# A change to a kernel

A Trainium2 kernel in raw Bass. Each change is traced through the code before it is run; then its result is given, and at the end why.

## The inputs

From the reference program:

~~~python
kernel_name = 'mk_adaln_d1_jaxref_r4_2e6611'
~~~

The reference program's inputs, by name, type and shape:

~~~text
L0_attn_x: float32 [16, 512, 256]
L0_attn_qkv_w: float32 [768, 256]
L0_attn_qkv_b: float32 [768]
L0_attn_proj_w: float32 [256, 256]
L0_attn_proj_b: float32 [256]
L0_ffn_gate_kernel: float32 [256, 16]
L0_ffn_gate_bias: float32 [16]
L0_ffn_w_gate: float32 [16, 256, 128]
L0_ffn_w_up: float32 [16, 256, 128]
L0_ffn_w_down: float32 [16, 128, 256]
L0_ffn_sw_gate: float32 [256, 256]
L0_ffn_sw_up: float32 [256, 256]
L0_ffn_sw_down: float32 [256, 256]
L0_c: float32 [16, 256]
L0_wmod: float32 [256, 1536]
~~~

## The kernel

This version passes the check below. Parts that the changes do not touch are left out, as marked.

~~~python
from contextlib import ExitStack
import numpy as np
import concourse.bass as bass
from concourse import mybir
F32 = mybir.dt.float32
F32R = mybir.dt.float32r
BF16 = mybir.dt.bfloat16
ALU = mybir.AluOpType
ACT = mybir.ActivationFunctionType
AX = mybir.AxisListType
P = 128
NB, N, C = 16, 512, 256
H, HD = 16, 16
HALF = HD // 2
E, M = 16, 128
SLOTS = E + 2
TT = N // P
CT = C // P
Q4 = H // 4
LN_EPS = 1e-5
TOPK_EPS = 1e-20
ROUTE_SCALE = 2.5
GATE_MIN = 0.25
SM_SCALE = float(HD) ** -0.5
CONST_DMAS = 11
SENTINEL = -3.0e38
Q_PART = (0, 0, 1, 1, 0, 2)
K_PART = (0, 1, 0, 1, 2, 0)
GROUPS = len(Q_PART)
ROWS = GROUPS * HD
SHIFT_ROWS = 2
SA, CA, GA, GPB, SB, CB, GB = range(0, 14, 2)
MODS = 14
PAIRS = H * TT // 2
RING = PAIRS + 2
TILES = H * TT
GRP = TILES // 4
LN_STEPS = 3 * TT + 1
ROPE_STEPS = 12
PART_STEPS = 8
NORM_AT = (0, 3, 7, 10)
NORM_STEPS = 14
RT_STEPS = 32
STACK_DMAS = 2 * 2 * GROUPS
SHARED = SLOTS - E
MAX_SLOTS = range(1, 8)
EXP_GROUPS = {8: 4, 9: 3, 10: 3, 11: 3, 12: 3}
FOLDED = 3
FOLD_SLOTS = MAX_SLOTS[:-1]
ROWS_SLOT = MAX_SLOTS[-1] + 1
FOLD_STEPS = 5
LOAD_X = 3
LN1_STATS, LN1_ROWS, LN1_TURN, LN1_SPLIT = 9, 10, 11, 12
TAIL = 13
VW = HD + 1
def build(nc, x, cT, wmod, wqkv, qkb, vb, pw, pb, gk, gb, wffn, cosT, sinT, ident_in, tri_in, out):
    ctx = ExitStack()
    with ctx:
        def sb(name, shape, dt=F32):
            return ctx.enter_context(nc.sbuf_tensor(name, shape, dt))
        def sem(name):
            return ctx.enter_context(nc.semaphore(name))
# ... lines 63 to 71 left out
        ident = sb("ident", [P, P])
# ... lines 73 to 88 left out
        both = sb("both", [P, N])
        nrm = sb("nrm", [P, N])
# ... lines 91 to 108 left out
        cd = nc.dram_tensor("combine_rows", [E, N], F32, kind="Internal").ap()
        S4 = ctx.enter_context(nc.psum_tensor("S4", [P, 4, N], F32))
        S = [S4[:, i, :] for i in range(4)]
        G = ctx.enter_context(nc.psum_tensor("G", [P, N], F32))
        U = ctx.enter_context(nc.psum_tensor("U", [P, N], F32))
        Y = [ctx.enter_context(nc.psum_tensor(f"Y{i}", [P, N], F32)) for i in range(2)]
        O = S[3]
# ... lines 116 to 128 left out
        def cut(*shape):
            n = int(np.prod(shape))
            v = scratch[:, at[0]:at[0] + n]
            at[0] += n
            names = "abc"[:len(shape)]
            return v.rearrange(f"p ({' '.join(names)}) -> p {' '.join(names)}",
                               **dict(zip(names[1:], shape[1:]))) if len(shape) > 1 else v
# ... lines 136 to 142 left out
        comb = cut(TT, E)
# ... lines 144 to 148 left out
        def upper(ap):
            return ap.bitcast(BF16)[:, 1::2]
# ... lines 151 to 169 left out
        s_vb = sem("s_vb")
# ... lines 171 to 174 left out
        s_smx = sem("s_smx")
        s_ra = sem("s_ra")
        s_rd = sem("s_rd")
        s_fo = sem("s_fo")
# ... lines 179 to 192 left out
        s_ce = sem("s_ce")
        s_cdw = sem("s_cdw")
        s_cb = [sem(f"s_cb{i}") for i in range(3)]
        cb_uses = [len(range(i, E, 3)) for i in range(3)]
        s_g, s_u = sem("s_g"), sem("s_u")
        s_th = sem("s_th")
# ... lines 199 to 206 left out
        s_x2 = sem("s_x2")
        def later(b):
            return not isinstance(b, int) or b > 0
        x_t = x.rearrange("b (t p) c -> b p t c", p=P)
        out_t = out.rearrange("b (t p) c -> b p t c", p=P)
        ring_of, folded = {}, {}
        start = 0
        for e in MAX_SLOTS:
            rows = 0 if e == MAX_SLOTS[4] else None
            if e in FOLD_SLOTS:
                own = [("pair", start), ("rows", rows) if rows is not None else ("pair", start + 1)]
                start += sum(kind == "pair" for kind, _ in own)
                folded[e] = [("pair", start + j) for j in range(FOLDED)]
                start += FOLDED
                ring_of[e] = [own[0], folded[e][0], own[1]] + folded[e][1:]
            else:
                ring_of[e] = [("pair", k) for k in range(start, PAIRS)]
        ring_of[ROWS_SLOT] = [("rows", 1)]
        ring = [item for items in ring_of.values() for item in items]
        ring_at = {item: i for i, item in enumerate(ring)}
        assert len(ring) == RING and len(ring_at) == RING
        by_act = [any(item in pairs for pairs in folded.values()) for item in ring]
        nth = [by_act[:i + 1].count(by_act[i]) for i in range(RING)]
        ring_act, ring_dve = by_act.count(True), by_act.count(False)
        steps_of_folds = FOLD_STEPS * len(FOLD_SLOTS)
        def maxima_of(e):
            own = [item for item in ring_of[e] if item not in folded.get(e, [])]
            own.insert(2 if e in folded else len(own), ("fold", e - 1))
            return [item for item in own if item[0] != "fold" or item[1] in folded]
        half_done = {}
        for e in MAX_SLOTS:
            for item in maxima_of(e):
                pairs = [k for _, k in folded[item[1]]] if item[0] == "fold" else [item[1]] * (item[0] == "pair")
                for k in pairs:
                    half_done[k // (PAIRS // 2)] = item
        groups_of = {}
        start = 0
        for e, groups in EXP_GROUPS.items():
            groups_of[e] = list(range(start, start + groups))
            start += groups
        assert start == GRP
        rows_slot = [next(e for e in ring_of if ("rows", k) in ring_of[e]) for k in range(2)]
        block = ctx.enter_context(nc.Block())
        @block.sync
        def _(sp):
            def load_cb(f, x):
                if x < 3:
                    last = max(k for k in range(E) if k % 3 == x)
                    if later(f):
                        sp.wait_ge(s_fp, 2 * SLOTS * (f - 1) + 2 * (SHARED + last) + 1)
                else:
                    sp.wait_ge(s_fp, 2 * SLOTS * f + 2 * (SHARED + x - 3) + 1)
                sp.dma_start(cb[:, x % 3, :], cd[x, :].partition_broadcast(P)).then_inc(s_cb[x % 3], 16)
            def shift_rows(b, half):
                sp.wait_ge(s_rd, ring_dve * b + nth[ring_at[("rows", half)]])
                for part in range(SHIFT_ROWS):
                    dst = qs[ROWS + part:ROWS + part + 1, half * 8:half * 8 + 8, :] \
                        .rearrange("o h n -> o (h n)").rearrange("o (r q) -> o r q", q=P)
                    sp.dma_start(dst, mT[:, half, part, :]).then_inc(s_mrow[half], 16)
            def stack(n, t):
                for r in range(2):
                    sp.wait_ge(s_pp, PART_STEPS * n + 4 * t + 3 + r)
                    for g in range(GROUPS):
                        row = g * HD + r * HALF
                        dst = (qs, ks)[t][row:row + HALF, :, :]
                        src = parts[t][:, (Q_PART, K_PART)[t][g], r, :]
                        sp.dma_start(dst, src).then_inc(s_stk, 16)
            def load_x_ln(b, first):
                if first:
                    sp.wait_ge(s_ht1, 2)
                else:
                    sp.wait_ge(s_x2, 16 * b)
                    sp.nop(nofuse=True)
                sp.dma_start(xa[:, :, :], x_t[b + 1]).then_inc(s_xln, 16)
            def load_x_res(b, last):
                if last:
                    sp.wait_ge(s_x2, 16 * b)
                    sp.nop(nofuse=True)
                else:
                    sp.wait_ge(s_ht1, 2 * b + 4)
                    sp.nop(nofuse=True)
                sp.dma_start(xa[:, :, :], x_t[b]).then_inc(s_xres, 16)
            def store(f):
                sp.wait_ge(s_ya, 2 * f + 4)
                sp.nop(nofuse=True)
                sp.dma_start(out_t[f], x2[:, :, :]).then_inc(s_out, 16)
            def keep_residual(b, first):
                if first:
                    sp.wait_ge(s_wlo, 2 * SLOTS)
                else:
                    sp.wait_ge(s_out, 16 * b)
                    sp.nop(nofuse=True)
                sp.wait_ge(s_rs, 2 * b + 2)
                sp.dma_start(x2[:, :, :], xa[:, :, :]).then_inc(s_x2, 16)
            def combine_rows(b):
                sp.wait_ge(s_ce, b + 1)
                sp.nop(nofuse=True)
                for i in range(3):
                    if later(b):
                        sp.wait_ge(s_cb[i], 16 * cb_uses[i] * b)
                        sp.nop(nofuse=True)
                sp.dma_start(cd, nrm[0:E, :]).then_inc(s_cdw, 16)
                sp.wait_ge(s_cdw, 16 * b + 16)
                sp.nop(nofuse=True)
                for x in range(3):
                    load_cb(b, x)
            def iteration(b, first=False, last=False):
                f = b - 1
                for e in range(0 if first else 1, SLOTS):
                    if e == rows_slot[0] + 1:
                        shift_rows(b, 0)
                    if e == rows_slot[1] + 1:
                        shift_rows(b, 1)
                    if first:
                        if e >= 2:
                            sp.wait_ge(s_wlo, 2 * (e - 1))
                        sp.dma_start(stage[e % 2][:, 0:768], wffn[e]).then_inc(s_stage[e % 2], 16)
                    elif 3 <= e + 1 < E:
                        load_cb(f, e + 1)
                    if e == LOAD_X and not last:
                        load_x_ln(b, first)
                    if e == LN1_TURN:
                        load_x_res(b, last)
                    if e == TAIL and not last:
                        stack(b + 1, 0)
                    if e == TAIL + 1 and not last:
                        stack(b + 1, 1)
                combine_rows(b)
                if not first:
                    store(f)
                keep_residual(b, first)
# ... lines 338 to 340 left out
            for dst, src in ((c_raw.rearrange("p (c b) -> p c b", c=CT), cT.rearrange("(c p) b -> p c b", p=P)),
# ... lines 342 to 346 left out
                             (qkb_s[:, :], qkb), (pb_s[:, :], pb), (pw_s[:, :, :], pw)):
                sp.dma_start(dst, src).then_inc(s_const, 16)
            stack(0, 0)
            stack(0, 1)
# ... lines 351 to 371 left out
            def in_low(f, e):
                pool.wait_ge(s_ih, SLOTS * f + e + 1)
                if e >= 2 or later(f):
                    pool.wait_ge(s_dn, SLOTS * f + e - 1)
                pool.tensor_tensor(in_lo[:, e % 2, :], ff[:, e % 2, :], in_hi[:, e % 2, :].bitcast(F32),
                                   ALU.subtract).then_inc(s_fp, 1)
            def remainders(n, t, which):
                for r in range(2):
                    k = PART_STEPS * n + 4 * t + 2 * which + r
                    pool.wait_ge(s_pa, k + 1)
                    dst = rope_a[r] if which == 0 else parts[t][:, 2, r, :]
                    pool.tensor_tensor(dst, rope_a[r], parts[t][:, which, r, :], ALU.subtract).then_inc(s_pp, 1)
            def rstd(n, s_ln, ve, r, s_r):
                pool.wait_ge(s_ln, LN_STEPS * n + 2 * TT + 1)
                pool.tensor_tensor(r[:, :], ve[:, :], mhalf[:, :], ALU.pow).then_inc(s_r, 1)
# ... lines 387 to 395 left out
            def iteration(b, first=False, last=False):
                f = b - 1
                for e in range(0 if first else 1, SLOTS):
                    if first:
                        weights_lo(e)
                    if not first:
                        combine(f, e)
                    if not last:
                        if e == LN1_ROWS:
                            rstd(b + 1, s_ln1, ve1, rstd1, s_rstd1)
                        if e == TAIL:
                            remainders(b + 1, 0, 0)
                        if e == TAIL + 1:
                            remainders(b + 1, 1, 1)
                    if not first:
                        in_low(f, e)
                    if not last:
                        if e == TAIL:
                            remainders(b + 1, 0, 1)
                            remainders(b + 1, 1, 0)
                    if e == TAIL + 1:
                        rstd(b, s_ln2, ve2, rstd2, s_rstd2)
                combine(b, 0)
                in_low(b, 0)
# ... lines 420 to 432 left out
        def _(act):
            def mod(b, k):
                return modB[:, bass.ds(b * MODS + k, 1)]
            def gate_tanh(f, e):
                act.wait_ge(s_g, SLOTS * f + e + 1)
                if e >= 2 or later(f):
                    act.wait_ge(s_fp, 2 * SLOTS * f + 2 * e - 2)
                act.activation(ff[:, e % 2, :], G[:, :], ACT.Tanh, scale=0.5).then_inc(s_th, 1)
            def in_high(f, e):
                act.wait_ge(s_fd, 2 * SLOTS * f + 2 * e + 2)
                if e >= 2 or later(f):
                    act.wait_ge(s_dn, SLOTS * f + e - 1)
                act.activation(in_hi[:, e % 2, :], ff[:, e % 2, :], ACT.Copy).then_inc(s_ih, 1)
            def copy_pair(b, e, j):
                slot = FOLD_SLOTS.index(e)
                i = ring_at[folded[e][j]]
                act.wait_ge(s_smx, RING * b + i + 1)
                if slot >= 2:
                    act.wait_ge(s_fo, steps_of_folds * b + FOLD_STEPS * (slot - 1))
                lo = 2 if i % 2 == 0 else 0
                act.activation(tiles_b[slot % 2][:, 2 * j:2 * j + 2, :], S4[:, lo:lo + 2, :],
                               ACT.Copy).then_inc(s_ra, 1)
            def exp_group(b, g):
                for j in range(4):
                    s = 4 * g + j
                    act.wait_ge(s_st, TILES * b + s + 1)
                    if j == 0 and g == 1:
                        act.wait_ge(s_fo, steps_of_folds * (b + 1))
                    if j == 0 and g >= 2:
                        act.wait_ge(s_pv, GRP * b + g - 1)
                    act.activation(pt[:, g % 2, j, :], S[s % 3], ACT.Exp, scale=SM_SCALE).then_inc(s_ex, 1)
            def h_evac(b):
                for c in range(CT):
                    act.wait_ge(s_ht2, 2 * b + 2)
                    act.activation(hf[:, c, :], S[2 + c], ACT.Identity, scale=mod(b, CB + c),
                                   bias=mod(b, SB + c)).then_inc(s_he2, 1)
            def part_copies(n, t, which):
                for r in range(2):
                    if which == 0:
                        act.wait_ge(s_rope, ROPE_STEPS * n + 6 * t + 3 * (r + 1))
                    else:
                        act.wait_ge(s_pp, PART_STEPS * n + 4 * t + r + 1)
                    act.activation(parts[t][:, which, r, :], rope_a[r], ACT.Copy).then_inc(s_pa, 1)
            def proj_evac(b, c):
                act.wait_ge(s_pj, 2 * b + c + 1)
                act.activation(hf[:, c, :], S[2 + c], ACT.Identity, scale=mod(b, GA + c),
                               bias=mod(b, GPB + c)).then_inc(s_ae, 1)
            def logits_copy(b):
                act.wait_ge(s_lg, 2 * b + 1)
                act.copy(nrm[0:E, :], S[2][0:E, :]).then_inc(s_la, 1)
            def router_tanh(b):
                act.wait_ge(s_lg, 2 * b + 2)
                if later(b):
                    act.wait_ge(s_rt, RT_STEPS * b)
                act.activation(rv[:, :, :].rearrange("p t e -> p (t e)"), S[3][:, 0:TT * E], ACT.Tanh,
                               scale=0.5).then_inc(s_la, 1)
            def combine_copy(f):
                act.wait_ge(s_ct, f + 1)
                act.copy(nrm[0:E, :], S[0][0:E, :]).then_inc(s_ce, 1)
            def y_evac(f, splits):
                act.wait_ge(s_dn, SLOTS * (f + 1))
                for c in range(CT):
                    act.wait_ge(s_hs2, splits)
                    act.activation(hf[:, c, :], Y[c][:, :], ACT.Copy, scale=mod(f, GB + c)).then_inc(s_ye, 1)
            def h_high(b, first):
                act.wait_ge(s_he2, 2 * b + 2)
                if not first:
                    act.wait_ge(s_u, SLOTS * b)
                for c in range(CT):
                    act.activation(h_hi[:, c, :], hf[:, c, :], ACT.Copy).then_inc(s_hh2, 1)
            def weights_hi(e):
                act.wait_ge(s_stage[e % 2], 16 * (e // 2 + 1))
                st = stage[e % 2]
                act.activation(wgu_hi[:, e, :, :, :].rearrange("p a c m -> p (a c m)"), st[:, 0:512],
                               ACT.Copy).then_inc(s_whi, 1)
                act.activation(wd_hi[:, e, :], st[:, 512:768], ACT.Copy).then_inc(s_whi, 1)
            def iteration(b, first=False, last=False):
                f = b - 1
                for e in range(0 if first else 1, SLOTS):
                    gs = groups_of.get(e, [])
                    if e == LN1_TURN:
                        for g in gs[0:1]:
                            exp_group(b, g)
                    if first:
                        weights_hi(e)
                    else:
                        gate_tanh(f, e)
                    for j in range(len(folded.get(e, []))):
                        copy_pair(b, e, j)
                    for g in gs[1:3] if e == LN1_TURN else gs[0:3]:
                        exp_group(b, g)
                    if e == TAIL and not last:
                        part_copies(b + 1, 0, 0)
                    if e == TAIL + 1 and not last:
                        part_copies(b + 1, 1, 1)
                    if e == SLOTS - 1:
                        h_high(b, first)
                    if e == TAIL + 3:
                        logits_copy(b)
                    if not first:
                        in_high(f, e)
                    for g in gs[3:]:
                        exp_group(b, g)
                    if e == TAIL:
                        if not last:
                            part_copies(b + 1, 0, 1)
                        proj_evac(b, 0)
                        if not last:
                            part_copies(b + 1, 1, 0)
                        proj_evac(b, 1)
                    if e == TAIL + 2:
                        h_evac(b)
                    if e == TAIL + 3:
                        router_tanh(b)
                gate_tanh(b, 0)
                if not first:
                    y_evac(f, 2 * b + 2)
                combine_copy(b)
                in_high(b, 0)
# ... lines 552 to 566 left out
        def _(pe):
            def split_mm(out_ap, w_hi, w_lo, x_hi, x_lo, first, last):
                pe.matmul(out_ap, w_hi, x_hi, start=first, stop=False)
                pe.matmul(out_ap, w_hi, x_lo, start=False, stop=False)
                return pe.matmul(out_ap, w_lo, upper(x_hi), start=False, stop=last)
            def gate(f, e, turned=False):
                if e == 0:
                    pe.wait_ge(s_hs2, 2 * f + 2)
                if e or later(f):
                    pe.wait_ge(s_fd, 2 * SLOTS * f + 2 * e - 1)
                if e == LN1_TURN and turned:
                    pe.wait_ge(s_he1, 2 * f + 6)
                for c in range(CT):
                    mm = split_mm(G[:, :], wgu_hi[:, e, 0, c, :], wgu_lo[:, e, 0, c, :],
                                  h_hi[:, c, :], h_lo[:, c, :], c == 0, c == CT - 1)
                mm.then_inc(s_g, 1)
            def up(f, e):
                if e or later(f):
                    pe.wait_ge(s_fd, 2 * SLOTS * f + 2 * e)
                for c in range(CT):
                    mm = split_mm(U[:, :], wgu_hi[:, e, 1, c, :], wgu_lo[:, e, 1, c, :],
                                  h_hi[:, c, :], h_lo[:, c, :], c == 0, c == CT - 1)
                mm.then_inc(s_u, 1)
            def down(f, e, halves=range(CT)):
                for c in halves:
                    if c == 0:
                        pe.wait_ge(s_ih, SLOTS * f + e + 1)
                        pe.wait_ge(s_fp, 2 * SLOTS * f + 2 * e + 2)
                    mm = split_mm(Y[c][:, :], wd_hi[:, e, c * P:(c + 1) * P], wd_lo[:, e, c * P:(c + 1) * P],
                                  in_hi[:, e % 2, :], in_lo[:, e % 2, :], e == 0, e == SLOTS - 1)
                    if c == CT - 1:
                        mm.then_inc(s_dn, 1)
            def max_item(b, item):
                kind, k = item
                i = ring_at[item]
                banks = (S[2], S[3]) if i % 2 == 0 else (S[0], S[1])
                if i >= 2:
                    if by_act[i - 2]:
                        pe.wait_ge(s_ra, ring_act * b + nth[i - 2])
                    else:
                        pe.wait_ge(s_rd, ring_dve * b + nth[i - 2])
                elif i == 0:
                    pe.wait_ge(s_stk, 16 * STACK_DMAS * (b + 1))
                else:
                    pe.wait_ge(s_vb, TT * (b + 1))
                    if later(b):
                        pe.wait_ge(s_ce, b)
                        pe.wait_ge(s_ya, 2 * b)
                if kind == "pair":
                    for j in range(2):
                        h, q = divmod(2 * k + j, TT)
                        mm = pe.matmul(banks[j], qs[0:ROWS, h, q * P:(q + 1) * P], ks[0:ROWS, h, :],
                                       start=True, stop=True)
                    mm.then_inc(s_smx, 1)
                else:
                    pe.wait_ge(s_mm, 4 * b + 2 * k + 2)
                    for part in range(2):
                        mm = pe.transpose(S[3].bitcast(BF16)[0:32, part * P:(part + 1) * P],
                                          m12[:, k, part, :], ident_b[:, :])
                    mm.then_inc(s_smx, 1)
            def scores_times_v(b, g):
                quad, kt = divmod(g, TT)
                if g == 0:
                    pe.wait_ge(s_mrow[0], 32 * b + 32)
                    pe.wait_ge(s_rd, ring_dve * (b + 1) - 2)
                if quad == 2 and kt == 0:
                    pe.wait_ge(s_mrow[1], 32 * b + 32)
                for j in range(4):
                    s, h = 4 * g + j, 4 * quad + j
                    if s >= 3:
                        pe.wait_ge(s_ex, TILES * b + s - 2)
                    elif s == 2:
                        pe.wait_ge(s_rd, ring_dve * (b + 1) - 1)
                    pe.matmul(S[s % 3], ks[0:ROWS + SHIFT_ROWS, h, kt * P:(kt + 1) * P],
                              qs[0:ROWS + SHIFT_ROWS, h, :], start=True, stop=True).then_inc(s_st, 1)
                    if g and j % 2:
                        times_v(b, g - 1, range(j - 1, j + 1))
            def times_v(b, g, heads=range(4)):
                quad, kt = divmod(g, TT)
                if g == 0 and 0 in heads:
                    pe.wait_ge(s_rd, ring_dve * (b + 1))
                if kt == 0 and quad and 0 in heads:
                    pe.wait_ge(s_nm, NORM_STEPS * b + NORM_AT[quad - 1] + 1)
                for j in heads:
                    h = 4 * quad + j
                    pe.wait_ge(s_ex, TILES * b + 4 * g + j + 1)
                    mm = pe.matmul(O[32 * j:32 * j + 32, :], v_s[:, kt, h * VW:h * VW + 32], pt[:, g % 2, j, :],
                                   start=(kt == 0), stop=(kt == TT - 1))
                if 3 in heads:
                    mm.then_inc(s_pv, 1)
            def h_transposes(src, banks, s_ht):
                for c in range(CT):
                    for t in range(TT):
                        mm = pe.transpose(banks[c][:, t * P:(t + 1) * P], src[:, t, c * P:(c + 1) * P], ident[:, :])
                    mm.then_inc(s_ht, 1)
            def qk(n, t):
                if t == 0:
                    pe.wait_ge(s_hs1, 4 * n + 4)
                else:
                    pe.wait_ge(s_rope, ROPE_STEPS * n + 6)
                for r in range(2):
                    col = (2 * t + r) * P
                    for c in range(CT):
                        mm = split_mm(S[r], wqkv_hi[:, c, col:col + P], wqkv_lo[:, c, col:col + P],
                                      h1_hi[:, c, :], h1_lo[:, c, :], c == 0, c == CT - 1)
                    mm.then_inc(s_qk, 1)
            def v_proj(n):
                pe.wait_ge(s_rope, ROPE_STEPS * n + 12)
                for t in range(TT):
                    o = S[t // 2][:, (t % 2) * C:(t % 2 + 1) * C]
                    tok = slice(t * P, (t + 1) * P)
                    for c in range(CT):
                        pe.matmul(o, h1_hi[:, c, tok], wqkv_hi[:, c, 2 * C:], start=(c == 0), stop=False)
                        pe.matmul(o, h1_lo[:, c, tok], wqkv_hi[:, c, 2 * C:], start=False, stop=False)
                        mm = pe.matmul(o, upper(h1_hi[:, c, tok]), wqkv_lo[:, c, 2 * C:],
                                       start=False, stop=(c == CT - 1))
                    if t % 2:
                        mm.then_inc(s_v, 1)
            def projection(b, c):
                if c == 0:
                    pe.wait_ge(s_nm, NORM_STEPS * (b + 1))
                for i in range(CT):
                    mm = pe.matmul(S[2 + c], pw_s[:, i, c * P:(c + 1) * P], on[:, i, :],
                                   start=(i == 0), stop=(i == CT - 1))
                mm.then_inc(s_pj, 1)
            def back_transposes(src, banks, s_t):
                for t in range(TT):
                    for c in range(CT):
                        o = (t % 2) * C + c * P
                        mm = pe.transpose(banks[t // 2][:, o:o + P], src[:, c, t * P:(t + 1) * P], ident[:, :])
                    if t % 2:
                        mm.then_inc(s_t, 1)
            def logits(b):
                pe.wait_ge(s_he2, 2 * b + 2)
                for c in range(CT):
                    mm = pe.matmul(S[2][0:E, :], gk_s[:, c, :], hf[:, c, :], start=(c == 0), stop=(c == CT - 1))
                mm.then_inc(s_lg, 1)
            def logit_transposes(b):
                pe.wait_ge(s_la, 2 * b + 1)
                pe.nop(nofuse=True)
                for t in range(TT):
                    mm = pe.transpose(S[3][:, t * E:(t + 1) * E], nrm[0:E, t * P:(t + 1) * P], ident[0:E, 0:E])
                mm.then_inc(s_lg, 1)
            def combine_transposes(f):
                pe.wait_ge(s_rt, RT_STEPS * (f + 1))
                for t in range(TT):
                    mm = pe.transpose(S[0][0:E, t * P:(t + 1) * P], comb[:, t, :], ident[:, :])
                mm.then_inc(s_ct, 1)
            def iteration(b, first=False, last=False):
                f = b - 1
                for e in range(0 if first else 1, SLOTS):
                    items = ring_of.get(e, [])
                    gs = groups_of.get(e, [])
                    if e == LN1_TURN and not last:
                        pe.wait_ge(s_ln1, LN_STEPS * (b + 2))
                        if not first:
                            pe.wait_ge(s_fd, 2 * SLOTS * f + 2 * e)
                        h_transposes(xa, (G[:, :], U[:, :]), s_ht1)
                        for g in gs[0:1]:
                            scores_times_v(b, g)
                    if not first and e > 1:
                        gate(f, e, turned=not last)
                    if e != LN1_TURN or last:
                        for g in gs[0:1]:
                            scores_times_v(b, g)
                    if e in MAX_SLOTS:
                        max_item(b, items[0])
                    if e == TAIL:
                        times_v(b, GRP - 1)
                        if not last:
                            qk(b + 1, 0)
                    if not first:
                        up(f, e)
                    if e == TAIL + 2 and not last:
                        v_proj(b + 1)
                    for item in items[1:2]:
                        max_item(b, item)
                    if e == ROWS_SLOT:
                        if not first:
                            down(f, e - 1, range(CT)[0:1])
                        max_item(b, ("rows", 1))
                    for g in gs[1:2]:
                        scores_times_v(b, g)
                    if not first and e != ROWS_SLOT:
                        down(f, e - 1, range(CT)[0:1])
                    if e == TAIL + 3:
                        logits(b)
                    for item in items[2:3]:
                        max_item(b, item)
                    for g in gs[2:3]:
                        scores_times_v(b, g)
                    if not first:
                        down(f, e - 1, range(CT)[1:])
                    for item in items[3:]:
                        max_item(b, item)
                    for g in gs[3:]:
                        scores_times_v(b, g)
                    if e == TAIL:
                        projection(b, 0)
                        if not last:
                            qk(b + 1, 1)
                        projection(b, 1)
                    if e == TAIL + 1:
                        pe.wait_ge(s_ae, 2 * b + 2)
                        back_transposes(hf, S[2:4], s_at)
                    if e == TAIL + 2:
                        pe.wait_ge(s_ln2, LN_STEPS * (b + 1))
                        h_transposes(hft, S[2:4], s_ht2)
                    if e == TAIL + 3:
                        logit_transposes(b)
                gate(b, 0)
                up(b, 0)
                if not first:
                    down(f, SLOTS - 1)
                gate(b, 1)
                if not last:
                    pe.wait_ge(s_vb, TT * (b + 2))
                combine_transposes(b)
                if not first:
                    y_back(f, b + 1)
            def y_back(f, combines):
                pe.wait_ge(s_ce, combines)
                pe.wait_ge(s_ye, 2 * f + 2)
                back_transposes(hf, S[0:2], s_yt)
            pe.wait_ge(s_wmod, 16)
            pe.wait_ge(s_pre, SILU_STEPS)
            for k in range(6 * CT):
                for c in range(CT):
                    mm = pe.matmul(S[2][:, k * NB:(k + 1) * NB], wmod_v[:, c, k * P:(k + 1) * P],
                                   c_silu[:, c * NB:(c + 1) * NB], start=(c == 0), stop=(c == CT - 1))
            mm.then_inc(s_modp, 1)
            pe.wait_ge(s_ln1, LN_STEPS)
            h_transposes(xa, S[0:2], s_ht1)
# ... lines 800 to 805 left out
                iteration(b)
            iteration(NB - 1, last=True)
            f = NB - 1
            for e in range(1, SLOTS):
                if e > 1:
                    gate(f, e)
                up(f, e)
                down(f, e - 1)
            down(f, SLOTS - 1)
            y_back(f, NB)
        @block.vector
        def _(dve):
            def mod(b, k):
                return modB[:, bass.ds(b * MODS + k, 1)]
            def gated(f, e):
                dve.wait_ge(s_th, SLOTS * f + e + 1)
                dve.scalar_tensor_tensor(ff[:, e % 2, :], ff[:, e % 2, :], 1.0, G[:, :], ALU.add,
                                         ALU.mult).then_inc(s_fd, 1)
            def times_up(f, e):
                dve.wait_ge(s_u, SLOTS * f + e + 1)
                dve.wait_ge(s_fp, 2 * SLOTS * f + 2 * e + 1)
                dve.tensor_tensor(ff[:, e % 2, :], ff[:, e % 2, :], U[:, :], ALU.mult).then_inc(s_fd, 1)
            def max_item(b, item):
                kind, k = item
                if kind == "fold":
                    return fold(b, k)
                i = ring_at[item]
                lo = 2 if i % 2 == 0 else 0
                dve.wait_ge(s_smx, RING * b + i + 1)
                if kind == "rows":
                    src = S[3].bitcast(BF16)[0:32, 0:2 * P]
                    dve.tensor_copy(mT[:, k, :, :].rearrange("r a q -> r (a q)"), src).then_inc(s_rd, 1)
                    return
                dve.tensor_reduce(mx[:, 2 * k:2 * k + 2], S4[:, lo:lo + 2, :], AX.X, ALU.max,
                                  negate=True).then_inc(s_rd, 1)
                for half in range(2):
                    if half_done[half] == item:
                        dve.wait_ge(s_rd, ring_dve * b + nth[i])
                        split_maxima(b, half)
            def fold(b, e):
                slot = FOLD_SLOTS.index(e)
                k = steps_of_folds * b + FOLD_STEPS * slot
                tiles = tiles_b[slot % 2]
                dve.wait_ge(s_ra, ring_act * b + FOLDED * (slot + 1))
                n = N
                for step in range(FOLD_STEPS - 1):
# ... lines 852 to 864 left out
            def split_maxima(b, half):
                m = mx[:, 32 * half:32 * half + 32]
                dve.tensor_copy(m12[:, half, 0, :], m).then_inc(s_mm, 1)
                dve.wait_ge(s_mm, 4 * b + 2 * half + 1)
                dve.tensor_tensor(m12[:, half, 1, :], m, m12[:, half, 0, :], ALU.subtract).then_inc(s_mm, 1)
            def norm(b, quad):
# ... lines 871 to 876 left out
                else:
                    dve.wait_ge(s_rope, ROPE_STEPS)
                dve.transpose(nrm[:, :], O).then_inc(s_nm, 1)
                by_token = nrm[:, :].rearrange("p (k d) -> p k d", d=32)
                dve.wait_ge(s_nm, k + 1)
# ... lines 882 to 890 left out
            def ln_stats(n, st, mv, ve, s_ln):
                for t in range(TT):
                    dve.bn_stats(st[:, t, :], xa[:, t, :]).then_inc(s_ln, 1)
                for t in range(TT):
                    dve.wait_ge(s_ln, LN_STEPS * n + TT)
                    dve.nop(nofuse=True)
                    dve.bn_aggr(mv[:, t, :], st[:, t, :]).then_inc(s_ln, 1)
                dve.wait_ge(s_ln, LN_STEPS * n + 2 * TT)
                dve.tensor_scalar(ve[:, :], mv[:, :, 1], LN_EPS, None, ALU.add).then_inc(s_ln, 1)
            def ln_rows(n, dst, mv, r, s_ln, s_r):
                dve.wait_ge(s_r, n + 1)
                for t in range(TT):
                    dve.tensor_scalar(dst[:, t, :], xa[:, t, :], mv[:, t, 0:1], r[:, t:t + 1],
                                      ALU.subtract, ALU.mult).then_inc(s_ln, 1)
            def evacuate_h1(n, banks):
                for c in range(CT):
                    dve.wait_ge(s_ht1, 2 * n + c + 1)
                    dve.tensor_scalar(hf[:, c, :], banks[c], mod(n, CA + c), mod(n, SA + c),
                                      ALU.mult, ALU.add).then_inc(s_he1, 1)
# ... lines 910 to 917 left out
            def h_low(b):
                for c in range(CT):
                    dve.wait_ge(s_hh2, 2 * b + c + 1)
                    dve.tensor_tensor(h_lo[:, c, :], hf[:, c, :], h_hi[:, c, :].bitcast(F32),
                                      ALU.subtract).then_inc(s_hs2, 1)
# ... lines 923 to 942 left out
            def v_bias(n):
                for t in range(TT):
                    dve.wait_ge(s_v, 2 * n + t // 2 + 1)
                    dve.tensor_tensor(v_heads[t][:, :, 0:HD],
                                      S[t // 2][:, (t % 2) * C:(t % 2 + 1) * C].rearrange("p (h d) -> p h d", h=H),
                                      vb_s[:, :].rearrange("p (h d) -> p h d", h=H), ALU.add).then_inc(s_vb, 1)
            def add_y(f):
                x2f = x2[:, :, :].rearrange("p t c -> p (t c)")
                dve.wait_ge(s_x2, 16 * f + 16)
                for i in range(2):
                    dve.wait_ge(s_yt, 2 * f + i + 1)
                    dve.tensor_tensor(x2f[:, i * N:(i + 1) * N], S[i], x2f[:, i * N:(i + 1) * N],
                                      ALU.add).then_inc(s_ya, 1)
            def residual(b):
                xaf = xa[:, :, :].rearrange("p t c -> p (t c)")
                dve.wait_ge(s_xres, 16 * b + 16)
                for i in range(2):
                    dve.wait_ge(s_at, 2 * b + i + 1)
                    dve.tensor_tensor(xaf[:, i * N:(i + 1) * N], S[2 + i], xaf[:, i * N:(i + 1) * N],
                                      ALU.add).then_inc(s_rs, 1)
            top, mid, low, gs, rank = (rs_[:, i, :] for i in range(5))
            done = [0]
            def count(ins):
                ins.then_inc(s_rt, 1)
                done[0] += 1
            def router_step(b, ins):
                count(ins)
                dve.wait_ge(s_rt, RT_STEPS * b + done[0])
            def group_scores(b):
                done[0] = 0
                def step(ins):
                    router_step(b, ins)
                count(dve.memset(rw[:, :, E:E + 4], SENTINEL))
                dve.wait_ge(s_la, 2 * b + 2)
                step(dve.tensor_scalar(rv[:, :, :], rv[:, :, :], 0.5, 0.5, ALU.mult, ALU.add))
                step(dve.tensor_tensor(rv[:, :, :], rv[:, :, :],
                                       gb_s[:, :].unsqueeze(1).broadcast_to([P, TT, E]), ALU.add))
                v4 = rv[:, :, :].rearrange("p t (g k) -> p (t g) k", k=4)
                p2, q2 = rp, rq
                count(dve.tensor_tensor(p2, v4[:, :, 0:2], v4[:, :, 2:4], ALU.max))
                step(dve.tensor_tensor(q2, v4[:, :, 0:2], v4[:, :, 2:4], ALU.min))
                count(dve.tensor_tensor(top, p2[:, :, 0], p2[:, :, 1], ALU.max))
                count(dve.tensor_tensor(mid, p2[:, :, 0], p2[:, :, 1], ALU.min))
                step(dve.tensor_tensor(low, q2[:, :, 0], q2[:, :, 1], ALU.max))
                step(dve.tensor_tensor(mid, mid, low, ALU.max))
                step(dve.tensor_tensor(gs, top, mid, ALU.add))
            def group_ranks(b):
                def step(ins):
                    router_step(b, ins)
                dve.wait_ge(s_rt, RT_STEPS * b + done[0])
                gs3 = gs.rearrange("p (t g) -> p t g", g=4)
                other = gs3.unsqueeze(2).broadcast_to([P, TT, 4, 4])
                own = gs3.unsqueeze(3).broadcast_to([P, TT, 4, 4])
                gt = rk[:, 0, :].rearrange("p (t a b) -> p t a b", a=4, b=4)
                eq = rk[:, 1, :].rearrange("p (t a b) -> p t a b", a=4, b=4)
                count(dve.tensor_tensor(gt, other, own, ALU.is_gt))
                step(dve.tensor_tensor(eq, other, own, ALU.is_equal))
                eq2 = rk[:, 1, :].rearrange("p (t a) -> p t a", t=TT)
                step(dve.tensor_tensor(eq2, eq2, tri[:, :].unsqueeze(1).broadcast_to([P, TT, 16]), ALU.mult))
                step(dve.tensor_tensor(rk[:, 0, :], rk[:, 0, :], rk[:, 1, :], ALU.add))
                step(dve.tensor_reduce(rank, rk[:, 0, :].rearrange("p (a b) -> p a b", b=4), AX.X, ALU.add))
                step(dve.tensor_scalar(rank, rank, 1.5, None, ALU.is_lt))
                step(dve.tensor_tensor(rw[:, :, 0:E].rearrange("p t (g k) -> p t g k", k=4),
                                       rv[:, :, :].rearrange("p t (g k) -> p t g k", k=4),
                                       rank.rearrange("p (t g) -> p t g", g=4).unsqueeze(3)
                                       .broadcast_to([P, TT, 4, 4]), ALU.mult))
            def pick_experts(b):
                def step(ins):
                    router_step(b, ins)
                dve.wait_ge(s_rt, RT_STEPS * b + done[0])
                dve.nop(nofuse=True)
                for t in range(TT):
                    count(dve.max(r8[:, t, :], rw[:, t, 0:E]))
                dve.wait_ge(s_rt, RT_STEPS * b + done[0])
                step(dve.memset(r8[:, :, 4:8], SENTINEL))
                dve.nop(nofuse=True)
                for t in range(TT):
                    count(dve.match_replace(rr[:, t, :], r8[:, t, :], rw[:, t, :], -SENTINEL))
                dve.wait_ge(s_rt, RT_STEPS * b + done[0])
                step(dve.tensor_tensor(rsel[:, :, :], rr[:, :, 0:E], rw[:, :, 0:E], ALU.not_equal))
                step(dve.tensor_tensor(rsel[:, :, :], rsel[:, :, :], rw[:, :, 0:E], ALU.mult))
                step(dve.tensor_reduce(rsum[:, 0, :], rsel[:, :, :], AX.X, ALU.add))
                step(dve.tensor_scalar(rsum[:, 1, :], rsum[:, 0, :], TOPK_EPS, None, ALU.add))
                step(dve.reciprocal(rsum[:, 2, :], rsum[:, 1, :]))
                step(dve.scalar_tensor_tensor(comb[:, :, :], rsel[:, :, :], 0.5 * ROUTE_SCALE,
                                              rsum[:, 2, :].unsqueeze(2).broadcast_to([P, TT, E]),
                                              ALU.mult, ALU.mult))
                assert done[0] == RT_STEPS, done
            def iteration(b, first=False, last=False):
                f = b - 1
                for e in range(0 if first else 1, SLOTS):
                    items = ring_of.get(e, [])
                    gs = groups_of.get(e, [])
                    early = [g // 4 - 1 for g in gs[0:1] if g and g % 4 == 0]
                    late = [g // 4 - 1 for g in gs[1:] if g % 4 == 0]
                    if e == LN1_TURN and not last:
                        evacuate_h1(b + 1, (G[:, :], U[:, :]))
                    if not first:
                        gated(f, e)
                    work = maxima_of(e) if e in ring_of else []
                    for item in work[0:1]:
                        max_item(b, item)
                    if e == LN1_SPLIT and not last:
                        split_h1(b + 1)
                    for quad in early:
                        norm(b, quad)
                    if e == TAIL:
                        norm(b, Q4 - 1)
                        if not last:
                            rope(b + 1, 0)
                    if e == TAIL + 2:
                        ln_rows(b, hft, mv2, rstd2, s_ln2, s_rstd2)
                    if e == SLOTS - 1:
                        if first:
                            dve.wait_ge(s_wlo, 2 * SLOTS)
                        h_low(b)
                    if not first:
                        times_up(f, e)
                    if e == TAIL + 2 and not last:
                        v_bias(b + 1)
                    for item in work[1:]:
                        max_item(b, item)
                    for quad in late:
                        norm(b, quad)
                    if not last:
                        if e == LN1_STATS:
                            dve.wait_ge(s_xln, 16 * b + 32)
                            ln_stats(b + 1, st1, mv1, ve1, s_ln1)
                        if e == LN1_ROWS:
                            ln_rows(b + 1, xa, mv1, rstd1, s_ln1, s_rstd1)
                    if e == TAIL and not last:
                        rope(b + 1, 1)
                    if e == TAIL + 1:
                        residual(b)
                        dve.wait_ge(s_rs, 2 * b + 2)
                        ln_stats(b, st2, mv2, ve2, s_ln2)
                    if e == TAIL + 3:
                        group_scores(b)
                group_ranks(b)
                gated(b, 0)
                pick_experts(b)
                times_up(b, 0)
                if first:
                    dve.nop(nofuse=True).then_inc(s_ya, 2)
                else:
                    add_y(f)
            pre = [0]
            def step(ins):
                ins.then_inc(s_pre, 1)
                pre[0] += 1
                dve.wait_ge(s_pre, pre[0])
# ... lines 1094 to 1097 left out
            dve.wait_ge(s_const, 16 * CONST_DMAS)
            step(dve.tensor_copy(ident_b[:, :], ident[:, :]))
            dve.wait_ge(s_cact, 1)
            step(dve.tensor_scalar(c_tanh, c_tanh, 0.5, 0.5, ALU.mult, ALU.add))
# ... lines 1102 to 1139 left out
SILU_STEPS = 7
PRE_STEPS = SILU_STEPS + 2 + 6 + 10 + 1
# ... lines 1142 to 1148 left out
    def cols(w):
        return w.reshape(C, 2, M).transpose(1, 0, 2)
# ... lines 1151 to 1164 left out
def kernel(**inputs):
    import concourse.bacc as bacc
    from concourse.bass_utils import run_bass_kernel_spmd
    nc = bacc.Bacc("TRN2", target_bir_lowering=False, num_devices=1)
    arrays = {k: np.ascontiguousarray(v) for k, v in layouts({k: np.asarray(v) for k, v in inputs.items()}).items()}
    args = {k: nc.dram_tensor(k, v.shape, F32, kind="ExternalInput").ap() for k, v in arrays.items()}
    out = nc.dram_tensor("out", (NB, N, C), F32, kind="ExternalOutput").ap()
    build(nc, **args, out=out)
    r = run_bass_kernel_spmd(nc, [arrays], core_ids=[0])
    return r.results[0]["out"]
~~~

## The check

Each version is built for the chip and then run in the instruction-level simulator with its race detector on. The run must end, and the outputs must be finite and agree with the reference within bounds. A version can fail by a data race, a semaphore race, a deadlock, NaN or inf, wrong values, a read of memory that it has not written, or a refusal by the build. The simulator fills memory that was never written with NaN and refuses most reads of bytes that still belong to an earlier tile.

## Change 1, to the kernel above

~~~diff
--- before.py
+++ after.py
@@ -214,11 +214,11 @@
         for e in MAX_SLOTS:
             rows = 0 if e == MAX_SLOTS[4] else None
             if e in FOLD_SLOTS:
-                own = [("pair", start), ("rows", rows) if rows is not None else ("pair", start + 1)]
+                own = [("pair", start), ("pair", start + 1) if rows is None else ("rows", rows)]
                 start += sum(kind == "pair" for kind, _ in own)
                 folded[e] = [("pair", start + j) for j in range(FOLDED)]
                 start += FOLDED
-                ring_of[e] = [own[0], folded[e][0], own[1]] + folded[e][1:]
+                ring_of[e] = [folded[e][0], own[0], folded[e][1], own[1], folded[e][2]]
             else:
                 ring_of[e] = [("pair", k) for k in range(start, PAIRS)]
         ring_of[ROWS_SLOT] = [("rows", 1)]
@@ -227,11 +227,12 @@
         assert len(ring) == RING and len(ring_at) == RING
         by_act = [any(item in pairs for pairs in folded.values()) for item in ring]
         nth = [by_act[:i + 1].count(by_act[i]) for i in range(RING)]
+        rows_bank = [S[1] if ring_at[("rows", 0)] % 2 else S[3], S[3]]
         ring_act, ring_dve = by_act.count(True), by_act.count(False)
         steps_of_folds = FOLD_STEPS * len(FOLD_SLOTS)
         def maxima_of(e):
             own = [item for item in ring_of[e] if item not in folded.get(e, [])]
-            own.insert(2 if e in folded else len(own), ("fold", e - 1))
+            own.insert(1 if e in folded else len(own), ("fold", e - 1))
             return [item for item in own if item[0] != "fold" or item[1] in folded]
         half_done = {}
         for e in MAX_SLOTS:
@@ -488,7 +489,7 @@
                                scale=0.5).then_inc(s_la, 1)
             def combine_copy(f):
                 act.wait_ge(s_ct, f + 1)
-                act.copy(nrm[0:E, :], S[0][0:E, :]).then_inc(s_ce, 1)
+                act.copy(nrm[0:E, :], S[2][0:E, :]).then_inc(s_ce, 1)
             def y_evac(f, splits):
                 act.wait_ge(s_dn, SLOTS * (f + 1))
                 for c in range(CT):
@@ -517,7 +518,7 @@
                         weights_hi(e)
                     else:
                         gate_tanh(f, e)
-                    for j in range(len(folded.get(e, []))):
+                    for j in range(FOLDED if e in folded else 0)[:-1]:
                         copy_pair(b, e, j)
                     for g in gs[1:3] if e == LN1_TURN else gs[0:3]:
                         exp_group(b, g)
@@ -531,6 +532,8 @@
                         logits_copy(b)
                     if not first:
                         in_high(f, e)
+                    if e in folded:
+                        copy_pair(b, e, FOLDED - 1)
                     for g in gs[3:]:
                         exp_group(b, g)
                     if e == TAIL:
@@ -607,10 +610,11 @@
                         pe.wait_ge(s_rd, ring_dve * b + nth[i - 2])
                 elif i == 0:
                     pe.wait_ge(s_stk, 16 * STACK_DMAS * (b + 1))
+                    if later(b):
+                        pe.wait_ge(s_ce, b)
                 else:
                     pe.wait_ge(s_vb, TT * (b + 1))
                     if later(b):
-                        pe.wait_ge(s_ce, b)
                         pe.wait_ge(s_ya, 2 * b)
                 if kind == "pair":
                     for j in range(2):
@@ -621,7 +625,7 @@
                 else:
                     pe.wait_ge(s_mm, 4 * b + 2 * k + 2)
                     for part in range(2):
-                        mm = pe.transpose(S[3].bitcast(BF16)[0:32, part * P:(part + 1) * P],
+                        mm = pe.transpose(rows_bank[k].bitcast(BF16)[0:32, part * P:(part + 1) * P],
                                           m12[:, k, part, :], ident_b[:, :])
                     mm.then_inc(s_smx, 1)
             def scores_times_v(b, g):
@@ -710,7 +714,7 @@
             def combine_transposes(f):
                 pe.wait_ge(s_rt, RT_STEPS * (f + 1))
                 for t in range(TT):
-                    mm = pe.transpose(S[0][0:E, t * P:(t + 1) * P], comb[:, t, :], ident[:, :])
+                    mm = pe.transpose(S[2][0:E, t * P:(t + 1) * P], comb[:, t, :], ident[:, :])
                 mm.then_inc(s_ct, 1)
             def iteration(b, first=False, last=False):
                 f = b - 1
@@ -730,7 +734,8 @@
                         for g in gs[0:1]:
                             scores_times_v(b, g)
                     if e in MAX_SLOTS:
-                        max_item(b, items[0])
+                        for item in items[0:2]:
+                            max_item(b, item)
                     if e == TAIL:
                         times_v(b, GRP - 1)
                         if not last:
@@ -739,7 +744,7 @@
                         up(f, e)
                     if e == TAIL + 2 and not last:
                         v_proj(b + 1)
-                    for item in items[1:2]:
+                    for item in items[2:3]:
                         max_item(b, item)
                     if e == ROWS_SLOT:
                         if not first:
@@ -751,21 +756,21 @@
                         down(f, e - 1, range(CT)[0:1])
                     if e == TAIL + 3:
                         logits(b)
-                    for item in items[2:3]:
+                    for item in items[3:4]:
                         max_item(b, item)
                     for g in gs[2:3]:
                         scores_times_v(b, g)
                     if not first:
                         down(f, e - 1, range(CT)[1:])
-                    for item in items[3:]:
+                    for item in items[4:]:
                         max_item(b, item)
                     for g in gs[3:]:
                         scores_times_v(b, g)
                     if e == TAIL:
-                        projection(b, 0)
                         if not last:
                             qk(b + 1, 1)
-                        projection(b, 1)
+                        for c in range(CT):
+                            projection(b, c)
                     if e == TAIL + 1:
                         pe.wait_ge(s_ae, 2 * b + 2)
                         back_transposes(hf, S[2:4], s_at)
@@ -779,13 +784,12 @@
                 if not first:
                     down(f, SLOTS - 1)
                 gate(b, 1)
-                if not last:
-                    pe.wait_ge(s_vb, TT * (b + 2))
                 combine_transposes(b)
                 if not first:
-                    y_back(f, b + 1)
-            def y_back(f, combines):
-                pe.wait_ge(s_ce, combines)
+                    if not last:
+                        pe.wait_ge(s_vb, TT * (b + 2))
+                    y_back(f)
+            def y_back(f):
                 pe.wait_ge(s_ye, 2 * f + 2)
                 back_transposes(hf, S[0:2], s_yt)
             pe.wait_ge(s_wmod, 16)
@@ -812,7 +816,7 @@
                 up(f, e)
                 down(f, e - 1)
             down(f, SLOTS - 1)
-            y_back(f, NB)
+            y_back(f)
         @block.vector
         def _(dve):
             def mod(b, k):
@@ -833,7 +837,7 @@
                 lo = 2 if i % 2 == 0 else 0
                 dve.wait_ge(s_smx, RING * b + i + 1)
                 if kind == "rows":
-                    src = S[3].bitcast(BF16)[0:32, 0:2 * P]
+                    src = rows_bank[k].bitcast(BF16)[0:32, 0:2 * P]
                     dve.tensor_copy(mT[:, k, :, :].rearrange("r a q -> r (a q)"), src).then_inc(s_rd, 1)
                     return
                 dve.tensor_reduce(mx[:, 2 * k:2 * k + 2], S4[:, lo:lo + 2, :], AX.X, ALU.max,
@@ -1053,6 +1057,7 @@
                     if e == TAIL + 2:
                         ln_rows(b, hft, mv2, rstd2, s_ln2, s_rstd2)
                     if e == SLOTS - 1:
+                        group_ranks(b)
                         if first:
                             dve.wait_ge(s_wlo, 2 * SLOTS)
                         h_low(b)
@@ -1078,7 +1083,6 @@
                         ln_stats(b, st2, mv2, ve2, s_ln2)
                     if e == TAIL + 3:
                         group_scores(b)
-                group_ranks(b)
                 gated(b, 0)
                 pick_experts(b)
                 times_up(b, 0)
~~~

### Trace

1. The diff, hunk by hunk.
 - Ring order becomes `[f0, own0, f1, own1, f2]`; the `own` expression is rewritten.
 - `rows_bank` is new, and `maxima_of` inserts the fold at 1.
 - `combine_copy` reads S[2].
 - ACT copies j=0,1 before `in_high` and j=2 after it.
 - The `s_ce` wait moves from item 1 to item 0.
 - PE transposes of rows use `rows_bank[k]`.
 - `combine_transposes` writes S[2].
 - PE issues items 0 and 1 before `up`, then 2, 3 and 4 later.
 - At TAIL, `qk(b+1,1)` precedes both projections.
 - `y_back` loses its `s_ce` wait, and the `s_vb` wait moves next to it.
 - The DVE rows copy uses `rows_bank`.
 - `group_ranks` moves to e=17, before `h_low`.

2. Ring by hand. The `own` rewrite is equivalent. Slots 1 to 6 hold indices 0-4, 5-9, 10-14, 15-19, 20-24, 25-29; slot 7 holds 30-32 (pairs 29, 30, 31); rows 1 is 33. That is 30+3+1 = 34 = RING. `ring_act` is 18 and `ring_dve` is 16. In slot 5 own is pair 20 and rows 0, so rows 0 has index 23, which is odd.

3. Does rows 0 land in a free bank? `rows_bank[0]` is S[1]. Item 23 waits on item 21 (own0, S0/S1, read by DVE); item 22 occupies S2/S3; item 25 waits on 23. The DVE reads the same `rows_bank[k]`. The bank is free and both sides agree.

4. Rows 1 has odd index 33 but uses S[3], while item 32 also uses S2/S3. Is it ordered? PE waits `s_mm >= 4*b + 2*k + 2`, or 4b+4. `maxima_of(7)` is pairs 29, 30, 31, then fold 6, so `half_done[1]` is fold 6, behind the reduce of item 32 on the DVE's FIFO. The second half's split is the only source of that count, so the read of S[3] precedes the transposes. The group 0 scores wait `s_rd` 14 and 15 and the first `times_v` waits 16, matching nth of items 31, 32, 33.

5. Half 0: pairs 0-15. Slot 4's DVE work is pair 15, fold 3 (pairs 12-14), pair 16. The last to cover half 0 is fold 3, and pair 15 is before it. The body of `fold` is partly left out, so its own waits on mx are unseen and are not guessed at. Rows 0 needs `s_mm` 4b+2 in slot 5, after that fold. The order is usable.

6. Can the new order deadlock? Take a middle slot e=3 with indices 10-14.
 - PE: gate(f,3); item 10 waits on item 8 (DVE own1 of slot 2); item 11 waits on item 9 (ACT j=2 of slot 2). That copy follows `in_high(f,2)`, which needs `s_fd` 36f+6, `times_up(f,2)`, which needs `up(f,2)`: all issued in slot 2.
 - `up(f,3)` needs `s_fd` 36f+6. Item 12 waits on ACT j=0; down half 0 of e=2 needs `in_high(f,2)` and Pool's `in_low`; item 13 waits on DVE own0; item 14 waits on ACT j=1.
 - ACT: tanh, j0 (item 10), j1 (item 12, issued after `up`), `in_high(f,3)` after `times_up(f,3)`, then j2 (item 14).
 - DVE: gated, own0 (item 11), `times_up`, fold of slot 2 (`s_ra` 18b+6, its j2 copied already), own1 (item 13).
 Each wait points to something earlier, so no cycle appears.

7. First trip, e=1: item 0 waits `s_stk` and, for later b, `s_ce >= b`; item 1 waits `s_vb` and `s_ya >= 2b`. The latter now sits before `up(f,1)`. `s_ya` reaches 2b at the end of iteration b-1, from the nop's 2 or `add_y`, and needs no `up(f,1)`. At slot 7 item 32 waits on 30, which DVE reduces before `times_up`. Slot 8 has only rows 1 through its own branch; `items[1:]` slices there are empty. `range(0)[:-1]` is empty for slots without folds.

8. tiles_b reuse: slot index 2 waits `s_fo` 30b+5, the fold of slot index 0, performed in e=2. Slot index 5 waits 30b+20, the fold of index 3, in e=5 on the DVE. For slot index 0 of the next b, the copy now waits only on item 0 rather than item 1. PE order puts item 0 behind all `times_v` of the previous b, and item 0 still waits on all stack DMAs and `s_ce`. Where tiles_b lives is in left-out lines; nothing printed reads it across that gap.

9. Combine in S[2]: the prior reader is `logits_copy`, and PE already waited `s_la` 2b+1 before the logit transposes. `combine_transposes` also waits for `s_rt` 32(b+1). Next writer is item 0 of b+1 on S2/S3, gated by `s_ce >= b+1`. S[3]'s reader `router_tanh` finished before the router steps that feed the same `s_rt`. Both banks close.

10. `y_back` writes S0/S1 without `s_ce`. Those banks now hold V output, read by `v_bias(b+1)`; `s_vb >= TT*(b+2)` covers all four reads. In the first iteration there is no `y_back`, and item 1 waits `s_vb` itself. In the last iteration no V projection exists; the final `times_v` waits on every `s_ex`, so the exp reads are finished. For the final `y_back(15)`, S0/S1 were read by `add_y(14)`. `s_ye` 32 needs `s_dn`, hence `in_high(f,1)`, hence `times_up(f,1)`, which is behind `add_y(14)` in the DVE's strict FIFO. The Trainium skill's TensorE page states that matmuls complete in program order, which the PE links rely on.

11. TAIL order: qk t=1 waits `s_rope` 12n+6, produced by DVE `rope(b+1,0)` before `times_up`. ACT `proj_evac(b,0)` waits for `s_pj` after qk 1, while qk 1 waits on no projection. `part_copies(1,0)` needs rope 1, which needs qk 1, already issued. Rope is partly left out; the printed waits show no cycle. `s_pj` still counts c=0 and then c=1.

12. `group_ranks` at e=17: `group_scores` ran at e=16 and set `done[0]` to 10; ranks adds 7, picks adds the remaining 15 for 32. Its opening wait of 32b+10 has been met by DVE increments. It touches rk, rw and rank only; `gated(b,0)` then separates it from `pick_experts`, which waits on 17 again. Scratch placement is left out. The operations are unchanged, so operand legality does not move.

13. SP: `shift_rows(b,0)` at e=6 waits `s_rd` 16b+nth[23], rows 0 at the end of DVE slot 5. `load_cb` of expert 7 behind it is wanted by a later slot, so nothing feeds back.

14. Weighing: no printed wait is unmet and no bank is shared unordered. The riskiest new access is `combine_transposes` and its copy in S[2] against item 0, closed by `pe.wait_ge(s_ce, b)` under `i == 0`; next is `y_back` on S0/S1, closed by the `s_vb` wait. Residual doubt lies in the unseen fold body and aliases. The forecast is a pass.

Verdict before the run: it passes the check (chance of passing: 82 in 100).

### Result

The version passed the check.

## Why change 1 passed

A near version failed with a data race:

~~~text
PsumBankConflict: PSUM bank conflict (core 0): Activation READ(S4) and the earlier PE WRITE(S4) both use PSUM bank 3, partitions 0-31, and nothing orders them: the earlier instruction is PE instruction #128 and engine Activation is only synchronized with PE instructions through #126.
Prior Instruction I-2683 :  PE Matmult out=[dt.bfloat16@S4_set+3200:[[4096, 32], [1, 128]]] in=[dt.bfloat16@ident_b_set:[[128, 128], [1, 128]], dt.bfloat16@m12_set+32:[[128, 128], [1, 32]]] start_tensor_calc=True stop_tensor_calc=True is_transpose=True tile_size=(128, 32) tile_position=(0, 0)  update:S[s_smx]++1
[cut]
~~~

From that version to this one:

~~~diff
--- before.py
+++ after.py
@@ -228,4 +228,5 @@
         by_act = [any(item in pairs for pairs in folded.values()) for item in ring]
         nth = [by_act[:i + 1].count(by_act[i]) for i in range(RING)]
+        rows_bank = [S[1] if ring_at[("rows", 0)] % 2 else S[3], S[3]]
         ring_act, ring_dve = by_act.count(True), by_act.count(False)
         steps_of_folds = FOLD_STEPS * len(FOLD_SLOTS)
@@ -625,5 +626,5 @@
                     pe.wait_ge(s_mm, 4 * b + 2 * k + 2)
                     for part in range(2):
-                        mm = pe.transpose(S[3].bitcast(BF16)[0:32, part * P:(part + 1) * P],
+                        mm = pe.transpose(rows_bank[k].bitcast(BF16)[0:32, part * P:(part + 1) * P],
                                           m12[:, k, part, :], ident_b[:, :])
                     mm.then_inc(s_smx, 1)
@@ -837,5 +838,5 @@
                 dve.wait_ge(s_smx, RING * b + i + 1)
                 if kind == "rows":
-                    src = S[3].bitcast(BF16)[0:32, 0:2 * P]
+                    src = rows_bank[k].bitcast(BF16)[0:32, 0:2 * P]
                     dve.tensor_copy(mT[:, k, :, :].rearrange("r a q -> r (a q)"), src).then_inc(s_rd, 1)
                     return
~~~

The risky point is the rows item of slot 5. The new order `[folded[e][0], own[0], folded[e][1], own[1], folded[e][2]]` puts `("rows", 0)` at ring index 23. Index 22, a folded pair, fills S[2] and S[3] and is read by ACT in `copy_pair`. PE's wait for index 23 covers only index 21, so without a further wait the transposes cannot use S[3], while S[1], a bank of index 21, is free. The line `rows_bank = [S[1] if ring_at[("rows", 0)] % 2 else S[3], S[3]]` gives that bank, and PE and DVE both use it.

The near version kept `S[3]` in both places. Its message names a PE transpose of `m12_set+32` (half 0, part 1) into bank 3, and an Activation read of S4 synchronized only through PE #126, not #128. The reader is likely the copy of index 22, which the message does not name. In the kernel before the change rows 0 stood at even index 22, where S[3] was its own bank and the wait on index 20 freed it.

Rows 1, at index 33, still uses S[3]; the `s_mm` wait of 4b+4 holds it behind DVE's read of index 32. The deciding rule, one bank not used by two engines unordered, comes from the message and the Trainium skill's PSUM page.

The trace in hindsight. The forecast was right, and step 3 decided it: index 23, bank S[1], and the waits 23 on 21 and 25 on 23. One wording is false. Step 12 says group_ranks "touches rk, rw and rank only"; it also reads `gs`, `rv` and `tri`. Its writes are as named, and its counts 10 + 7 + 15 = 32 are right. Steps 4 and 5 lean on the left-out part of `fold`, step 8 on the unseen placement of tiles_b, step 12 on the scratch placement, and step 13 on the unseen `combine`. The pass settles those doubts for the simulator run; a chip run is not run.

To carry over. When a ring of PSUM items is reordered, recompute each item's index parity and check that every hard-coded bank still belongs to that parity, or that another wait covers the bank's last reader.
